# A change to a kernel

A Trainium2 kernel in Tile for eight cores. Each change is traced through the code before it is run; then its result is given, and at the end why.

## The inputs

From the reference program:

~~~python
kernel_name = 'mk_decoder_postln_d1_seqx_r4_f5e23c'
~~~

The reference program's inputs, by name, type and shape, before any split over the cores:

~~~text
x: bfloat16 [2, 1024, 256]
ctx_1024: bfloat16 [2, 77, 256]
mask_Bx1xSxS2_fk0: bfloat16 [2, 1, 1024, 77]
L0_attn_Wq: bfloat16 [256, 256]
L0_attn_bq: bfloat16 [256]
L0_attn_Wk: bfloat16 [256, 256]
L0_attn_bk: bfloat16 [256]
L0_attn_Wv: bfloat16 [256, 256]
L0_attn_bv: bfloat16 [256]
L0_attn_Wp: bfloat16 [256, 256]
L0_attn_bp: bfloat16 [256]
L0_xattn_Wq: bfloat16 [256, 256]
L0_xattn_bq: bfloat16 [256]
L0_xattn_Wk: bfloat16 [256, 256]
L0_xattn_bk: bfloat16 [256]
L0_xattn_Wv: bfloat16 [256, 256]
L0_xattn_bv: bfloat16 [256]
L0_xattn_Wo: bfloat16 [256, 256]
L0_xattn_bo: bfloat16 [256]
L0_ffn_Wg: bfloat16 [256, 8]
L0_ffn_W1: bfloat16 [8, 256, 512]
L0_ffn_b1: bfloat16 [8, 512]
L0_ffn_W2: bfloat16 [8, 512, 256]
L0_ffn_b2: bfloat16 [8, 256]
~~~

## The kernel

This version passes the check below. Lines that stand in the diff are not repeated here, as marked.

~~~python
import math
import concourse.bass as bass
import concourse.tile as tile
from concourse import mybir
from concourse.masks import make_identity
from concourse.kernels.custom_comms.mesh import tile_mesh_allgather_device
BF = mybir.dt.bfloat16
F32 = mybir.dt.float32
ALU = mybir.AluOpType
ACTF = mybir.ActivationFunctionType
AX = mybir.AxisListType
PSUM = bass.MemoryType.PSUM
EPS = 1e-5
def input_shard_spec():
    return {
        "x": ("core_a", None, None),
        "ctx_1024": ("core_a", None, None),
        "mask_Bx1xSxS2_fk0": ("core_a", None, ("core_b", "hbm"), None),
    }
def kernel(tc, ins, outs):
    nc = tc.nc
    x, ctx, msk = ins["x"], ins["ctx_1024"], ins["mask_Bx1xSxS2_fk0"]
    out = outs[0]
    from contextlib import ExitStack
# ... lines 25 to 53 stand in the diff
        ctxs = ctile([77, 256], BF, "ctxs")
        nc.sync.dma_start(out=ctxs[:], in_=ctx[0])
        ms = ctile([128, 2, 77], BF, "ms")
        nc.sync.dma_start(out=ms[:], in_=msk[0, 0].rearrange("(p j) k -> p j k", j=2))
        wg = ctile([128, 2, 8], BF, "wg")
        nc.sync.dma_start(out=wg[:], in_=ins["L0_ffn_Wg"].rearrange("(cb p) e -> p cb e", p=128))
        b2 = ctile([8, 256], BF, "b2")
        nc.sync.dma_start(out=b2[:], in_=ins["L0_ffn_b2"][:, :])
# ... lines 62 to 74 stand in the diff
        nc.gpsimd.affine_select(out=hmask[:], in_=hmask[:], pattern=[[16, 8]], compare_op=ALU.is_ge, fill=0.0, base=15, channel_multiplier=-1)
        hmaskf = ctile([128, 8, 128], BF, "hmaskf")
# ... lines 77 to 327 stand in the diff
~~~

## The check

Each version is built for the chip and then run in the instruction-level simulator with its race detector on. The run must end, and the outputs must be finite and agree with the reference within bounds. A version can fail by a data race, a semaphore race, a deadlock, NaN or inf, wrong values, a read of memory that it has not written, or a refusal by the build. The simulator fills memory that was never written with NaN and refuses most reads of bytes that still belong to an earlier tile. Tile gives a tile its slot at its first write; tiles of one tag take their slots in the order in which the code first writes them, while other ready work may be reordered; a deadlock over slots is found when the kernel is built. The race detector takes semaphore waits and drains, with what follows from them, as order. Queue order serves between TensorE's matmuls and transposes, except in the row-tile case below; on another engine it does not order a compute instruction's write after an earlier compute instruction's read, whatever the distance. It also counts as data races, when nothing orders them, two engines on one PSUM bank and 32-partition quadrant, reads included; two matmuls from different row tiles of one tiling mode into one bank and quadrant; and two Pool instructions in which different Q7 cores both read or both write the same 16 partitions, the cores being counted from each operand's start partition. A wait on an engine's compute instruction covers its earlier compute instructions. Most reads of SBUF or PSUM bytes last written under another tensor's name are refused, padding included.

## Change 1, to the kernel above

~~~diff
--- before.py
+++ after.py
@@ -25,29 +25,48 @@
     with ExitStack() as es:
         cpool = es.enter_context(tc.tile_pool(name="const", bufs=1))
         wpool = es.enter_context(tc.tile_pool(name="work", bufs=2))
-        ppool = es.enter_context(tc.tile_pool(name="pexp", bufs=4))
+        ppool = es.enter_context(tc.tile_pool(name="pexp", bufs=6))
         scps = es.enter_context(tc.tile_pool(name="scps", bufs=2, space=PSUM))
-        mmps = es.enter_context(tc.tile_pool(name="mmps", bufs=2, space=PSUM))
-        yps_pool = es.enter_context(tc.tile_pool(name="yps", bufs=2, space=PSUM))
+        mmps = es.enter_context(tc.tile_pool(name="mmps", bufs=3, space=PSUM))
+        yps_pool = es.enter_context(tc.tile_pool(name="yps", bufs=1, space=PSUM))
         def ctile(shape, dt, name):
             return cpool.tile(shape, dt, name=name, tag=name)
-        pid = nc.sync.partition_id()
-        X = ctile([128, 8, 256], BF, "X")
-        nc.sync.dma_start(out=X[:], in_=x[0].rearrange("(p j) c -> p j c", j=8))
+        def mm_bf(shape, name="tp"):
+            return mmps.tile(shape, BF, name=name, tag="mm")
+        def mm_f(shape, name="mmf"):
+            return mmps.tile(shape, F32, name=name, tag="mm")
+        vcopy = nc.vector.tensor_copy
+        acopy = nc.scalar.copy
+        dummy = ctile([128, 512], BF, "dummy")
+        nc.vector.memset(dummy[:].bitcast(mybir.dt.uint32), 0)
+        for _ in range(2):
+            dps = scps.tile([128, 2, 512], F32, name="sc", tag="sc")
+            for i in range(4):
+                nc.tensor.matmul(dps[:, i % 2, :], lhsT=dummy[:, 0:128], rhs=dummy[:], start=True, stop=True)
         W = {}
         def loadw(eng, key, name):
             W[name] = ctile([128, 2, 256], BF, "W_" + name)
             eng.dma_start(out=W[name][:], in_=ins[key].rearrange("(ob p) c -> p ob c", p=128))
+        xT = ctile([128, 2, 8, 128], BF, "xT")
+        for cb in range(2):
+            nc.sync.dma_start(out=xT[:, cb].rearrange("p a b -> p (a b)"), in_=x[0][:, cb * 128:(cb + 1) * 128], transpose=True)
         loadw(nc.scalar, "L0_attn_Wk", "k")
+        loadw(nc.scalar, "L0_attn_Wq", "q")
+        pid = nc.gpsimd.partition_id()
         xo = ctile([128, 2, 256], BF, "xo")
         base = (pid % 4) * 256
-        nc.sync.dma_start(out=xo[:], in_=x[0, bass.ds(base, 256), :].rearrange("(p j) c -> p j c", j=2))
-        loadw(nc.scalar, "L0_attn_Wq", "q")
-        loadw(nc.sync, "L0_attn_Wv", "v")
+        nc.gpsimd.dma_start(out=xo[:], in_=x[0, bass.ds(base, 256), :].rearrange("(p j) c -> p j c", j=2))
+        ident = ctile([128, 128], BF, "ident")
+        make_identity(nc, ident[:])
+        loadw(nc.scalar, "L0_attn_Wv", "v")
         brow = ctile([44, 128], BF, "brow")
-        for i, k in enumerate(["L0_attn_bq", "L0_attn_bk", "L0_attn_bv", "L0_xattn_bq", "L0_xattn_bk", "L0_xattn_bv"]):
-            nc.gpsimd.dma_start(out=brow[2 * i:2 * i + 2, :], in_=ins[k].rearrange("(r p) -> r p", p=128))
-        nc.gpsimd.dma_start(out=brow[12:44, :], in_=ins["L0_ffn_b1"].rearrange("e (hb p) -> (e hb) p", p=128))
+        def lb(i, k):
+            nc.sync.dma_start(out=brow[2 * i:2 * i + 2, :], in_=ins[k].rearrange("(r p) -> r p", p=128))
+        lb(0, "L0_attn_bq")
+        lb(1, "L0_attn_bk")
+        for i, k in enumerate(["L0_attn_bv", "L0_xattn_bq", "L0_xattn_bk", "L0_xattn_bv"]):
+            lb(2 + i, k)
+        nc.sync.dma_start(out=brow[12:44, :], in_=ins["L0_ffn_b1"].rearrange("e (hb p) -> (e hb) p", p=128))
         loadw(nc.sync, "L0_attn_Wp", "p")
         for n in "qkvo":
             loadw(nc.sync, "L0_xattn_W" + n, "x" + n)
@@ -62,13 +81,11 @@
         bpr = ctile([128, 2, 256], BF, "bpr")
         nc.sync.dma_start(out=bpr[:, 0, :], in_=ins["L0_attn_bp"][:].partition_broadcast(128))
         nc.sync.dma_start(out=bpr[:, 1, :], in_=ins["L0_xattn_bo"][:].partition_broadcast(128))
-        w1 = ctile([128, 8, 2, 512], BF, "w1")
-        w2 = ctile([128, 8, 4, 256], BF, "w2")
+        w1 = [ctile([128, 2, 512], BF, f"w1_{e}") for e in range(8)]
+        w2 = [ctile([128, 4, 256], BF, f"w2_{e}") for e in range(8)]
         for e in range(8):
-            nc.sync.dma_start(out=w1[:, e], in_=ins["L0_ffn_W1"][e].rearrange("(cb p) h -> p cb h", p=128))
-            nc.sync.dma_start(out=w2[:, e], in_=ins["L0_ffn_W2"][e].rearrange("(hb p) d -> p hb d", p=128))
-        ident = ctile([128, 128], BF, "ident")
-        make_identity(nc, ident[:])
+            nc.sync.dma_start(out=w1[e][:], in_=ins["L0_ffn_W1"][e].rearrange("(cb p) h -> p cb h", p=128))
+            nc.sync.dma_start(out=w2[e][:], in_=ins["L0_ffn_W2"][e].rearrange("(hb p) d -> p hb d", p=128))
         hmask = ctile([128, 8], BF, "hmask")
         nc.gpsimd.memset(hmask[:], 1.0)
         nc.gpsimd.affine_select(out=hmask[:], in_=hmask[:], pattern=[[-16, 8]], compare_op=ALU.is_ge, fill=0.0, base=0, channel_multiplier=1)
@@ -77,251 +94,345 @@
         nc.gpsimd.tensor_copy(hmaskf[:], hmask[:].unsqueeze(2).to_broadcast([128, 8, 128]))
         nhalf = ctile([128, 1], F32, "nhalf")
         nc.gpsimd.memset(nhalf[:], -0.5)
-        def mm_bf(shape, name="tp"):
-            return mmps.tile(shape, BF, name=name, tag="mm")
-        def mm_f(shape, name="mmf"):
-            return mmps.tile(shape, F32, name=name, tag="mm")
+        V = [ctile([128, 16, 17], BF, f"V{j}") for j in range(8)]
+        for j in range(8):
+            nc.gpsimd.memset(V[j][:, :, 16:17], 1.0)
         def transpose_blocks(dst, srcs, eng, kp=128):
             ps = mm_bf([128, len(srcs), kp + kp % 2])
             for i, s in enumerate(srcs):
                 nc.tensor.transpose(ps[:, i, :kp], s, ident[:kp, :kp])
             eng(dst, ps[:, :, :kp])
-        vcopy = nc.vector.tensor_copy
-        acopy = nc.scalar.copy
-        sg, alpha, wT = {}, {}, {}
-        def prep_bin(n):
-            sg[n] = ctile([128, 2, 256], BF, "sg_" + n)
-            nc.scalar.activation(sg[n][:], W[n][:], ACTF.Sign)
-            alpha[n] = ctile([128, 2], F32, "alpha_" + n)
-            nc.vector.tensor_reduce(alpha[n][:], W[n][:], op=ALU.add, axis=AX.X, apply_absolute_value=True)
-            sc = {"q": 0.25 / 256.0}.get(n, 1.0 / 256.0)
-            nc.vector.tensor_scalar(alpha[n][:], alpha[n][:], sc, None, ALU.mult)
-            src = sg[n]
-            if n in "vp":
-                src = ctile([128, 2, 256], BF, "sb_" + n)
-                for ob in range(2):
-                    nc.vector.tensor_scalar(src[:, ob], sg[n][:, ob], alpha[n][:, ob:ob + 1], None, ALU.mult)
-            return src
+        def flat(ap):
+            return ap.rearrange("p b o -> p (b o)")
+        asum, wT = {}, {}
         def prep_T(n, src, eng):
             wT[n] = ctile([128, 2, 2, 128], BF, "wT_" + n)
             transpose_blocks(wT[n][:].rearrange("p a b o -> p (a b) o"),
                              [src[:, ob, cb * 128:(cb + 1) * 128] for cb in range(2) for ob in range(2)], eng)
-        bT = ctile([128, 44], F32, "bT")
-        bTps = mm_bf([128, 44])
-        nc.tensor.transpose(bTps[:], brow[:], ident[:44, :44])
-        vcopy(bT[:], bTps[:])
-        bqs = ctile([128, 4], F32, "bqs")
-        nc.vector.tensor_scalar(bqs[:, 0:2], bT[:, 0:2], 0.25, None, ALU.mult)
-        nc.vector.tensor_scalar(bqs[:, 2:4], bT[:, 6:8], 0.25, None, ALU.mult)
-        xT = ctile([128, 2, 8, 128], BF, "xT")
-        for cb in range(2):
-            for jh in range(2):
-                transpose_blocks(xT[:, cb, jh * 4:(jh + 1) * 4, :],
-                                 [X[:, jh * 4 + j, cb * 128:(cb + 1) * 128] for j in range(4)], vcopy)
-        prep_T("k", prep_bin("k"), vcopy)
-        KT = ctile([128, 2, 1024], BF, "KT")
-        for G in range(2):
-            for nh in range(2):
-                ps = mm_f([128, 512])
-                for cb in range(2):
-                    nc.tensor.matmul(ps[:], lhsT=wT["k"][:, cb, G, :], rhs=xT[:, cb, nh * 4:(nh + 1) * 4, :].rearrange("p a b -> p (a b)"),
-                                     start=cb == 0, stop=cb == 1)
-                nc.vector.tensor_scalar(KT[:, G, nh * 512:(nh + 1) * 512], ps[:], alpha["k"][:, G:G + 1], bT[:, 2 + G:3 + G], ALU.mult, ALU.add)
-        prep_T("q", prep_bin("q"), vcopy)
+        def scaled(f):
+            return lambda o, i: nc.vector.tensor_scalar(o, i, f, None, ALU.mult)
+        def sign_of(n):
+            sg = ctile([128, 2, 256], BF, "sg_" + n)
+            nc.scalar.activation(sg[:], W[n][:], ACTF.Sign)
+            return sg
+        def abs_rows(n):
+            asum[n] = ctile([128, 2], F32, "asum_" + n)
+            nc.vector.tensor_reduce(asum[n][:], W[n][:], op=ALU.add, axis=AX.X, apply_absolute_value=True)
+        def scale_rows(n, sg):
+            sb = ctile([128, 2, 256], BF, "sb_" + n)
+            for ob in range(2):
+                nc.vector.tensor_scalar(sb[:, ob], sg[:, ob], asum[n][:, ob:ob + 1], 1.0 / 256.0, ALU.mult, ALU.mult)
+            return sb
+        sgk = sign_of("k")
+        sgq = sign_of("q")
+        prep_T("k", sgk, scaled(1.0 / 256.0))
+        abs_rows("k")
         xoT = ctile([128, 2, 2, 128], BF, "xoT")
         transpose_blocks(xoT[:].rearrange("p a b o -> p (a b) o"),
                          [xo[:, j, cb * 128:(cb + 1) * 128] for cb in range(2) for j in range(2)], vcopy)
-        def q_blocks(qT_in, wname, scale, bias, j, tag):
-            res = []
-            for G in range(2):
-                ps = mm_f([128, 128])
-                for cb in range(2):
-                    nc.tensor.matmul(ps[:], lhsT=wT[wname][:, cb, G, :], rhs=qT_in[cb], start=cb == 0, stop=cb == 1)
-                qt = wpool.tile([128, 128], BF, name="qt", tag="qt")
-                nc.vector.tensor_scalar(qt[:], ps[:], scale[G], bias[G], ALU.mult, ALU.add)
-                qb = wpool.tile([128, 8, 128], BF, name="qblk", tag=f"{tag}{G}")
-                nc.vector.tensor_tensor(qb[:], qt[:].unsqueeze(1).to_broadcast([128, 8, 128]), hmaskf[:], ALU.mult)
-                res.append(qb)
-            return res
-        Qb = [q_blocks([xoT[:, cb, j, :] for cb in range(2)], "q",
-                       [alpha["q"][:, G:G + 1] for G in range(2)], [bqs[:, G:G + 1] for G in range(2)], j, f"qa{j}")
-              for j in range(2)]
-        prep_T("v", prep_bin("v"), vcopy)
-        V = ctile([128, 8, 16, 17], BF, "V")
-        nc.gpsimd.memset(V[:, :, :, 16:17], 1.0)
-        for j in range(8):
-            ps = mm_f([128, 256])
-            for cb in range(2):
-                nc.tensor.matmul(ps[:], lhsT=xT[:, cb, j, :], rhs=wT["v"][:, cb].rearrange("p b o -> p (b o)"), start=cb == 0, stop=cb == 1)
-            vcopy(V[:, j, :, 0:16], ps[:].rearrange("p (h d) -> p h d", d=16))
-        def attention(qblk, kT, v, nkb, kp, yps, em=None, shift=0.0):
-            first = True
+        prep_T("q", sgq, scaled(0.25 / 256.0))
+        abs_rows("q")
+        bT = ctile([128, 44], F32, "bT")
+        bTps = mm_bf([128, 4])
+        nc.tensor.transpose(bTps[:], brow[0:4, :], ident[:4, :4])
+        nc.vector.tensor_scalar(bT[:, 0:2], bTps[:, 0:2], 0.25, None, ALU.mult)
+        vcopy(bT[:, 2:4], bTps[:, 2:4])
+        KT = [[ctile([128, 512], BF, f"KT{G}{nh}") for nh in range(2)] for G in range(2)]
+        def k_proj(G, nh, act):
+            ps = mm_f([128, 512])
+            for cb in range(2):
+                nc.tensor.matmul(ps[:], lhsT=wT["k"][:, cb, G, :], rhs=flat(xT[:, cb, nh * 4:(nh + 1) * 4, :]), start=cb == 0, stop=cb == 1)
+            if act:
+                nc.scalar.activation(KT[G][nh][:], ps[:], ACTF.Identity, scale=asum["k"][:, G:G + 1], bias=bT[:, 2 + G:3 + G])
+            else:
+                nc.vector.tensor_scalar(KT[G][nh][:], ps[:], asum["k"][:, G:G + 1], bT[:, 2 + G:3 + G], ALU.mult, ALU.add)
+        Qb = [[None, None], [None, None]]
+        qts = {}
+        def q_proj(G):
+            ps = mm_f([128, 2, 128])
+            for cb in range(2):
+                nc.tensor.matmul(ps[:].rearrange("p a b -> p (a b)"), lhsT=wT["q"][:, cb, G, :], rhs=flat(xoT[:, cb]), start=cb == 0, stop=cb == 1)
+            qts[G] = ctile([128, 2, 128], BF, f"qt{G}")
+            nc.vector.tensor_scalar(qts[G][:], ps[:], asum["q"][:, G:G + 1], bT[:, G:G + 1], ALU.mult, ALU.add)
+        def q_mask(G, j):
+            Qb[j][G] = ctile([128, 8, 128], BF, f"qblk{j}{G}")
+            nc.vector.tensor_tensor(Qb[j][G][:], qts[G][:, j].unsqueeze(1).to_broadcast([128, 8, 128]), hmaskf[:], ALU.mult)
+        k_proj(0, 0, True)
+        q_proj(0)
+        q_mask(0, 0)
+        k_proj(0, 1, True)
+        def attention(qblk, kT, v, nkb, yps, shift, lag):
+            pend = []
+            started = []
+            def pv():
+                P, G, kb = pend.pop(0)
+                for h in range(8):
+                    nc.tensor.matmul(yps[:, G * 8 + h, :], lhsT=P[:, h, :], rhs=v(kb, G * 8 + h), start=not started, stop=kb == nkb - 1, skip_group_check=True)
+                    started.append(1)
             for G in range(2):
                 for kb in range(nkb):
                     ps = scps.tile([128, 8, 128], F32, name="sc", tag="sc")
                     for hf in range(2):
-                        nc.tensor.matmul(ps[:kp, hf * 4:(hf + 1) * 4, :], lhsT=kT(G, kb), rhs=qblk[G][:, hf * 4:(hf + 1) * 4, :], start=True, stop=True)
+                        nc.tensor.matmul(ps[:, hf * 4:(hf + 1) * 4, :], lhsT=kT(G, kb), rhs=qblk[G][:, hf * 4:(hf + 1) * 4, :], start=True, stop=True)
                     P = ppool.tile([128, 8, 128], BF, name="P", tag="P")
-                    nc.scalar.activation(P[:kp], ps[:kp], ACTF.Exp, bias=-shift)
-                    if em is not None:
-                        P2 = ppool.tile([128, 8, 128], BF, name="P2", tag="P2", bufs=2)
-                        nc.vector.tensor_tensor(P2[:kp], P[:kp], em.unsqueeze(1).to_broadcast([kp, 8, 128]), ALU.mult)
-                        P = P2
-                    for h in range(8):
-                        nc.tensor.matmul(yps[:, G * 8 + h, :], lhsT=P[:kp, h, :], rhs=v(kb, G * 8 + h), start=first, stop=kb == nkb - 1, skip_group_check=True)
-                        first = False
-        yps = []
-        for j in range(2):
+                    nc.scalar.activation(P[:], ps[:], ACTF.Exp, bias=-shift)
+                    pend.append((P, G, kb))
+                    if len(pend) > lag:
+                        pv()
+                    yield
+            while pend:
+                pv()
+        def self_attention(j):
             t = yps_pool.tile([128, 16, 17], F32, name="yps", tag="yps")
-            yps.append(t)
-            attention(Qb[j], lambda G, kb: KT[:, G, kb * 128:(kb + 1) * 128], lambda kb, h: V[:, kb, h, :], 8, 128, t, shift=40.0)
-            if j == 0:
-                prep_T("p", prep_bin("p"), vcopy)
-                for n in ("xq", "xk", "xv", "xo"):
-                    prep_T(n, W[n], vcopy)
-                bb = ctile([128, 2, 128, 2], BF, "bb")
-                biasP = ctile([128, 2, 256], F32, "biasP")
-                for i, (bi, wn) in enumerate([(4, "p"), (10, "xo")]):
-                    for cb in range(2):
-                        nc.vector.tensor_copy(bb[:, cb, :, i], bT[:, bi + cb:bi + cb + 1].to_broadcast([128, 128]))
-                    ps = mm_f([128, 256])
-                    for cb in range(2):
-                        nc.tensor.matmul(ps[:], lhsT=bb[:, cb, :, i], rhs=wT[wn][:, cb].rearrange("p b o -> p (b o)"), start=cb == 0, stop=cb == 1)
-                    nc.vector.tensor_tensor(biasP[:, i, :], ps[:], bpr[:, i, :], ALU.add)
-                xr = ctile([128, 2, 256], F32, "xr")
-                for jj in range(2):
-                    nc.gpsimd.tensor_tensor(xr[:, jj], xo[:, jj], biasP[:, 0], ALU.add)
-                cT = ctile([128, 2, 77], BF, "cT")
-                transpose_blocks(cT[:], [ctxs[:, cb * 128:(cb + 1) * 128] for cb in range(2)], vcopy, kp=77)
-                K2 = ctile([128, 2, 77], BF, "K2")
-                for G in range(2):
-                    ps = mm_f([128, 77])
-                    for cb in range(2):
-                        nc.tensor.matmul(ps[:], lhsT=wT["xk"][:, cb, G, :], rhs=cT[:, cb, :], start=cb == 0, stop=cb == 1)
-                    nc.vector.tensor_scalar(K2[:, G], ps[:], bT[:, 8 + G:9 + G], None, ALU.add)
-                V2 = ctile([77, 16, 17], BF, "V2")
-                nc.gpsimd.memset(V2[:, :, 16:17], 1.0)
-                ps = mm_f([77, 256])
+            yps[j] = t
+            yield from attention(Qb[j], lambda G, kb: KT[G][kb // 4][:, (kb % 4) * 128:(kb % 4 + 1) * 128], lambda kb, h: V[kb][:, h, :], 8, t, 40.0, 1)
+            yield
+        yps = [None, None]
+        S = {}
+        def v_proj(j):
+            ps = mm_f([128, 256])
+            for cb in range(2):
+                nc.tensor.matmul(ps[:], lhsT=xT[:, cb, j, :], rhs=flat(wT["v"][:, cb]), start=cb == 0, stop=cb == 1)
+            vcopy(V[j][:, :, 0:16], ps[:].rearrange("p (h d) -> p h d", d=16))
+        def side():
+            abs_rows("v")
+            prep_T("v", scale_rows("v", sign_of("v")), vcopy)
+            for j in range(8):
+                v_proj(j)
+            yield
+            q_proj(1)
+            q_mask(1, 0)
+            k_proj(1, 0, False)
+            yield
+            k_proj(1, 1, False)
+            yield
+            q_mask(0, 1)
+            q_mask(1, 1)
+            yield
+        def side2():
+            ps = mm_bf([128, 44])
+            nc.tensor.transpose(ps[:], brow[:], ident[:44, :44])
+            vcopy(bT[:, 4:44], ps[:, 4:44])
+            abs_rows("p")
+            prep_T("p", scale_rows("p", sign_of("p")), vcopy)
+            yield
+            for n in ("xk", "xv"):
+                prep_T(n, W[n], vcopy)
+            yield
+            cT = ctile([128, 2, 77], BF, "cT")
+            transpose_blocks(cT[:], [ctxs[:, cb * 128:(cb + 1) * 128] for cb in range(2)], vcopy, kp=77)
+            K2 = ctile([128, 2, 77], BF, "K2")
+            K2b = ctile([128, 2, 8, 77], BF, "K2b")
+            for G in range(2):
+                ps = mm_f([128, 77])
                 for cb in range(2):
-                    nc.tensor.matmul(ps[:], lhsT=cT[:, cb, :], rhs=wT["xv"][:, cb].rearrange("p b o -> p (b o)"), start=cb == 0, stop=cb == 1)
-                vcopy(V2[:, :, 0:16], ps[:].rearrange("p (h d) -> p h d", d=16))
-                mmin = ctile([128, 2], F32, "mmin")
-                nc.vector.tensor_reduce(mmin[:], ms[:], op=ALU.min, axis=AX.X)
-                md = ctile([128, 2, 77], F32, "md")
-                emq = ctile([128, 2, 77], BF, "emq")
-                for jj in range(2):
-                    nc.vector.tensor_scalar(md[:, jj], ms[:, jj], mmin[:, jj:jj + 1], None, ALU.subtract)
-                nc.scalar.activation(emq[:], md[:], ACTF.Exp, scale=-1e6)
-                emT = ctile([77, 2, 128], BF, "emT")
-                ps = mm_bf([77, 2, 128])
-                for jj in range(2):
-                    nc.tensor.transpose(ps[:, jj, :], emq[:, jj, :], ident[:])
-                vcopy(emT[:], ps[:])
+                    nc.tensor.matmul(ps[:], lhsT=wT["xk"][:, cb, G, :], rhs=cT[:, cb, :], start=cb == 0, stop=cb == 1)
+                nc.vector.tensor_scalar(K2[:, G], ps[:], bT[:, 8 + G:9 + G], 0.25, ALU.add, ALU.mult)
+                nc.vector.tensor_tensor(K2b[:, G], K2[:, G].unsqueeze(1).to_broadcast([128, 8, 77]), hmaskf[:, :, :77], ALU.mult)
+            S["K2b"] = K2b
+            yield
+            V2 = ctile([77, 16, 17], BF, "V2")
+            nc.gpsimd.memset(V2[:, :, 16:17], 1.0)
+            ps = mm_f([77, 256])
+            for cb in range(2):
+                nc.tensor.matmul(ps[:], lhsT=cT[:, cb, :], rhs=flat(wT["xv"][:, cb]), start=cb == 0, stop=cb == 1)
+            vcopy(V2[:, :, 0:16], ps[:].rearrange("p (h d) -> p h d", d=16))
+            S["V2"] = V2
+            yield
+            for n in ("xq", "xo"):
+                prep_T(n, W[n], vcopy)
+            yield
+            biasP = ctile([128, 2, 256], F32, "biasP")
+            for i, (bi, wn) in enumerate([(4, "p"), (10, "xo")]):
+                bb = ctile([128, 2, 128], BF, f"bb{i}")
+                for cb in range(2):
+                    nc.vector.tensor_copy(bb[:, cb, :], bT[:, bi + cb:bi + cb + 1].to_broadcast([128, 128]))
+                ps = mm_f([128, 256])
+                for cb in range(2):
+                    nc.tensor.matmul(ps[:], lhsT=bb[:, cb, :], rhs=flat(wT[wn][:, cb]), start=cb == 0, stop=cb == 1)
+                nc.vector.tensor_tensor(biasP[:, i, :], ps[:], bpr[:, i, :], ALU.add)
+            xr = ctile([128, 2, 256], F32, "xr")
+            for jj in range(2):
+                nc.gpsimd.tensor_tensor(xr[:, jj], xo[:, jj], biasP[:, 0], ALU.add)
+            S["biasP"], S["xr"] = biasP, xr
+            yield
+            mmin = ctile([128, 2], F32, "mmin")
+            nc.vector.tensor_reduce(mmin[:], ms[:], op=ALU.min, axis=AX.X)
+            md = ctile([128, 2, 77], F32, "md")
+            emq = ctile([128, 2, 77], BF, "emq")
+            for jj in range(2):
+                nc.vector.tensor_scalar(md[:, jj], ms[:, jj], mmin[:, jj:jj + 1], None, ALU.subtract)
+            nc.scalar.activation(emq[:], md[:], ACTF.Exp, scale=-1e6)
+            emT = ctile([77, 2, 128], BF, "emT")
+            ps = mm_bf([77, 2, 128])
+            for jj in range(2):
+                nc.tensor.transpose(ps[:, jj, :], emq[:, jj, :], ident[:])
+            vcopy(emT[:], ps[:])
+            S["emT"] = emT
+            yield
+        def wt(shape, dt, name, **kw):
+            return wpool.tile(shape, dt, name=name, tag=name, **kw)
         def layernorm(z, outs_):
-            st = wpool.tile([128, 6], F32, name="bst", tag="bst")
+            st = wt([128, 6], F32, "bst")
             nc.vector.bn_stats(st[:], z)
-            mv = wpool.tile([128, 2], F32, name="bmv", tag="bmv")
+            mv = wt([128, 2], F32, "bmv")
             nc.vector.bn_aggr(mv[:], st[:])
-            ve = wpool.tile([128, 1], F32, name="bve", tag="bve")
+            ve = wt([128, 1], F32, "bve")
             nc.vector.tensor_scalar(ve[:], mv[:, 1:2], EPS, None, ALU.add)
-            rs = wpool.tile([128, 1], F32, name="brs", tag="brs")
+            rs = wt([128, 1], F32, "brs")
             nc.gpsimd.tensor_tensor(rs[:], ve[:], nhalf[:], ALU.pow)
             for o in outs_:
                 nc.vector.tensor_scalar(o, z, mv[:, 0:1], rs[:], ALU.subtract, ALU.mult)
-        def norm_heads(yp, tag):
-            rd = wpool.tile([128, 16, 1], F32, name="rd", tag="rd")
+        def norm_heads(yp):
+            rd = wt([128, 16, 1], F32, "rd")
             nc.vector.reciprocal(rd[:], yp[:, :, 16:17])
-            yn = wpool.tile([128, 16, 16], BF, name="yn", tag="yn")
+            yn = wt([128, 16, 16], BF, "yn")
             nc.vector.tensor_tensor(yn[:], yp[:, :, 0:16], rd[:].to_broadcast([128, 16, 16]), ALU.mult)
             return yn[:].rearrange("p h d -> p (h d)")
         def toT(src, tag):
-            t = wpool.tile([128, 2, 128], BF, name="tT", tag=tag)
+            t = wt([128, 2, 128], BF, tag)
             transpose_blocks(t[:], [src[:, cb * 128:(cb + 1) * 128] for cb in range(2)], vcopy)
             return t
-        oall = ctile([128, 2, 256], BF, "oall")
-        for j in range(2):
-            yn = norm_heads(yps[j], "a")
+        x2s, x2Ts, gates, accs = [None] * 2, [None] * 2, [None] * 2, [None] * 2
+        def post(j):
+            yn = norm_heads(yps[j])
+            yield
             yT = toT(yn, "yT")
+            yield
             ps = mm_f([128, 256])
             for cb in range(2):
-                nc.tensor.matmul(ps[:], lhsT=yT[:, cb, :], rhs=wT["p"][:, cb].rearrange("p b o -> p (b o)"), start=cb == 0, stop=cb == 1)
-            z = wpool.tile([128, 256], F32, name="z", tag="z")
-            nc.vector.tensor_tensor(z[:], ps[:], xr[:, j], ALU.add)
-            x1 = wpool.tile([128, 256], F32, name="x1", tag="x1")
-            x1b = wpool.tile([128, 256], BF, name="x1b", tag="x1b")
+                nc.tensor.matmul(ps[:], lhsT=yT[:, cb, :], rhs=flat(wT["p"][:, cb]), start=cb == 0, stop=cb == 1)
+            z = wt([128, 256], F32, "z")
+            nc.vector.tensor_tensor(z[:], ps[:], S["xr"][:, j], ALU.add)
+            x1 = wt([128, 256], F32, "x1")
+            x1b = wt([128, 256], BF, "x1b")
             layernorm(z[:], [x1b[:], x1[:]])
+            yield
+            yield
             x1T = toT(x1b, "x1T")
-            xr1 = wpool.tile([128, 256], F32, name="xr1", tag="xr1")
-            nc.gpsimd.tensor_tensor(xr1[:], x1[:], biasP[:, 1], ALU.add)
-            q2 = q_blocks([x1T[:, cb, :] for cb in range(2)], "xq", [0.25, 0.25], [bqs[:, 2 + G:3 + G] for G in range(2)], j, "q2")
-            y2 = yps_pool.tile([128, 16, 17], F32, name="y2", tag="yps")
-            attention(q2, lambda G, kb: K2[:, G], lambda kb, h: V2[:, h, :], 1, 77, y2, em=emT[:, j, :])
-            y2n = norm_heads(y2, "x")
-            y2T = toT(y2n, "y2T")
+            xr1 = wt([128, 256], F32, "xr1")
+            nc.gpsimd.tensor_tensor(xr1[:], x1[:], S["biasP"][:, 1], ALU.add)
+            yield
+            ps = mm_f([128, 2, 128])
+            for G in range(2):
+                for cb in range(2):
+                    nc.tensor.matmul(ps[:, G, :], lhsT=wT["xq"][:, cb, G, :], rhs=x1T[:, cb, :], start=cb == 0 and G == 0, stop=cb == 1, skip_group_check=True)
+            q2 = wt([128, 2, 128], BF, "q2")
+            nc.vector.tensor_tensor(q2[:], ps[:], bT[:, 6:8].unsqueeze(2).to_broadcast([128, 2, 128]), ALU.add)
+            yield
+            y2 = mm_f([128, 16, 17], "y2")
+            first = True
+            for G in range(2):
+                sp = scps.tile([128, 8, 128], F32, name="sc", tag="sc")
+                for h in range(8):
+                    nc.tensor.matmul(sp[:77, h, :], lhsT=S["K2b"][:, G, h, :], rhs=q2[:, G, :], start=h % 4 == 0, stop=True, skip_group_check=True)
+                P = ppool.tile([128, 8, 128], BF, name="P", tag="P")
+                nc.scalar.activation(P[:77], sp[:77], ACTF.Exp)
+                P2 = ppool.tile([128, 8, 128], BF, name="P2", tag="P2", bufs=2)
+                nc.vector.tensor_tensor(P2[:77], P[:77], S["emT"][:, j].unsqueeze(1).to_broadcast([77, 8, 128]), ALU.mult)
+                for h in range(8):
+                    nc.tensor.matmul(y2[:, G * 8 + h, :], lhsT=P2[:77, h, :], rhs=S["V2"][:, G * 8 + h, :], start=first, stop=True, skip_group_check=True)
+                    first = False
+                yield
+            y2n = norm_heads(y2)
+            yield
+            y2T = toT(y2n, "yT")
+            yield
             ps = mm_f([128, 256])
             for cb in range(2):
-                nc.tensor.matmul(ps[:], lhsT=y2T[:, cb, :], rhs=wT["xo"][:, cb].rearrange("p b o -> p (b o)"), start=cb == 0, stop=cb == 1)
-            z2 = wpool.tile([128, 256], F32, name="z2", tag="z2")
+                nc.tensor.matmul(ps[:], lhsT=y2T[:, cb, :], rhs=flat(wT["xo"][:, cb]), start=cb == 0, stop=cb == 1)
+            z2 = wt([128, 256], F32, "z")
             nc.vector.tensor_tensor(z2[:], ps[:], xr1[:], ALU.add)
-            x2 = wpool.tile([128, 256], F32, name="x2", tag="x2")
-            x2b = wpool.tile([128, 256], BF, name="x2b", tag="x2b")
+            x2 = wt([128, 256], F32, "x2")
+            x2b = wt([128, 256], BF, "x2b")
             layernorm(z2[:], [x2b[:], x2[:]])
+            yield
+            yield
             x2T = toT(x2b, "x2T")
+            x2Ts[j] = x2T
+            yield
             lps = mm_f([128, 8])
             for cb in range(2):
                 nc.tensor.matmul(lps[:], lhsT=x2T[:, cb, :], rhs=wg[:, cb, :], start=cb == 0, stop=cb == 1)
-            lg = wpool.tile([128, 8], F32, name="lg", tag="lg")
+            lg = wt([128, 8], F32, "lg")
             vcopy(lg[:], lps[:])
-            mx = wpool.tile([128, 8], F32, name="mx", tag="mx")
+            mx = wt([128, 8], F32, "mx")
             nc.vector.max(out=mx[:], in_=lg[:])
-            nm = wpool.tile([128, 1], F32, name="nm", tag="nm")
+            nm = wt([128, 1], F32, "nm")
             nc.vector.tensor_scalar(nm[:], mx[:, 0:1], -1.0, None, ALU.mult)
-            top2 = wpool.tile([128, 8], F32, name="top2", tag="top2")
-            nc.vector.memset(top2[:, 2:8], 3e38)
+            top2 = wt([128, 8], F32, "top2")
+            nc.gpsimd.memset(top2[:, 2:8], 3e38)
             vcopy(top2[:, 0:2], mx[:, 0:2])
-            rep = wpool.tile([128, 8], F32, name="rep", tag="rep")
+            rep = wt([128, 8], F32, "rep")
             nc.vector.match_replace(out=rep[:], in_to_replace=top2[:], in_values=lg[:], imm_value=-3e38)
-            sel = wpool.tile([128, 8], F32, name="sel", tag="sel")
+            sel = wt([128, 8], F32, "sel")
             nc.vector.tensor_tensor(sel[:], rep[:], lg[:], ALU.not_equal)
-            pe = wpool.tile([128, 8], F32, name="pe", tag="pe")
+            yield
+            pe = wt([128, 8], F32, "pe")
             nc.scalar.activation(pe[:], lg[:], ACTF.Exp, bias=nm[:])
-            sp = wpool.tile([128, 8], F32, name="sp", tag="sp")
-            ssum = wpool.tile([128, 1], F32, name="ssum", tag="ssum")
+            sp = wt([128, 8], F32, "sp")
+            ssum = wt([128, 1], F32, "ssum")
             nc.vector.tensor_tensor(sp[:], pe[:], sel[:], ALU.mult)
             nc.vector.tensor_reduce(ssum[:], sp[:], op=ALU.add, axis=AX.X)
             nc.vector.reciprocal(ssum[:], ssum[:])
-            gate = wpool.tile([128, 8], F32, name="gate", tag="gate")
+            gate = wt([128, 8], F32, "gate")
             nc.vector.tensor_scalar(gate[:], sp[:], ssum[:], None, ALU.mult)
-            gateb = wpool.tile([128, 8], BF, name="gateb", tag="gateb")
+            gateb = wt([128, 8], BF, "gateb")
             vcopy(gateb[:], gate[:])
+            gates[j] = gate
+            yield
             gps = mm_bf([8, 128])
             nc.tensor.transpose(gps[:], gateb[:], ident[:])
-            gT = wpool.tile([8, 128], BF, name="gT", tag="gT")
+            gT = wt([8, 128], BF, "gT")
             vcopy(gT[:], gps[:])
             bps = mm_f([128, 256])
             nc.tensor.matmul(bps[:], lhsT=gT[:], rhs=b2[:], start=True, stop=True)
-            acc = wpool.tile([128, 256], F32, name="acc", tag="acc0")
+            acc = wt([128, 256], F32, f"acc0_{j}")
             nc.vector.tensor_tensor(acc[:], bps[:], x2[:], ALU.add)
+            accs[j] = acc
+            yield
+        def moe(j):
             for e in range(8):
-                hT = wpool.tile([128, 4, 128], BF, name="hT", tag="hT", bufs=3)
-                hps = mm_f([128, 4, 128])
-                for hb in range(4):
-                    for cb in range(2):
-                        nc.tensor.matmul(hps[:, hb, :], lhsT=w1[:, e, cb, hb * 128:(hb + 1) * 128], rhs=x2T[:, cb, :],
-                                         start=(hb == 0 and cb == 0), stop=cb == 1, skip_group_check=True)
-                for hb in range(4):
-                    b = bT[:, 12 + e * 4 + hb:13 + e * 4 + hb]
-                    if hb % 2 == 0:
-                        nc.vector.tensor_scalar(hT[:, hb], hps[:, hb], b, 0.0, ALU.add, ALU.max)
-                    else:
-                        nc.scalar.activation(hT[:, hb], hps[:, hb], ACTF.Relu, bias=b)
+                hps = scps.tile([128, 2, 512], F32, name="sc", tag="sc")
+                for b in range(2):
+                    for i in range(2):
+                        hb = 2 * b + i
+                        for cb in range(2):
+                            nc.tensor.matmul(hps[:, b, i * 128:(i + 1) * 128], lhsT=w1[e][:, cb, hb * 128:(hb + 1) * 128], rhs=x2Ts[j][:, cb, :],
+                                             start=(i == 0 and cb == 0), stop=cb == 1, skip_group_check=True)
+                hT = [wt([128, 2, 128], BF, f"hT{b}", bufs=3) for b in range(2)]
+                for i in range(2):
+                    ba = bT[:, 12 + e * 4 + i:13 + e * 4 + i]
+                    bd = bT[:, 14 + e * 4 + i:15 + e * 4 + i]
+                    nc.scalar.activation(hT[0][:, i], hps[:, 0, i * 128:(i + 1) * 128], ACTF.Relu, bias=ba)
+                    nc.vector.tensor_scalar(hT[1][:, i], hps[:, 1, i * 128:(i + 1) * 128], bd, 0.0, ALU.add, ALU.max)
+                yield
                 yp = mm_f([128, 256])
                 for hb in range(4):
-                    nc.tensor.matmul(yp[:], lhsT=hT[:, hb], rhs=w2[:, e, hb, :], start=hb == 0, stop=hb == 3)
-                nacc = wpool.tile([128, 256], F32, name="acc", tag=f"acc{(e + 1) % 2}")
-                nc.vector.scalar_tensor_tensor(nacc[:], yp[:], gate[:, e:e + 1], acc[:], ALU.mult, ALU.add)
-                acc = nacc
-            layernorm(acc[:], [oall[:, j, :]])
-        every = ctile([128, 8, 512], BF, "every")
-        tile_mesh_allgather_device(tc, every[:], oall[:].rearrange("p a b -> p (a b)"), "R p f -> S p R f", replica_groups=[list(range(8))])
-        nc.sync.dma_start(out=out.rearrange("b t c -> (b t c)").rearrange("(r p f) -> p r f", r=8, p=128), in_=every[:])
+                    nc.tensor.matmul(yp[:], lhsT=hT[hb // 2][:, hb % 2], rhs=w2[e][:, hb, :], start=hb == 0, stop=hb == 3)
+                nacc = wt([128, 256], F32, f"acc{(e + 1) % 2}_{j}")
+                nc.vector.scalar_tensor_tensor(nacc[:], yp[:], gates[j][:, e:e + 1], accs[j][:], ALU.mult, ALU.add)
+                accs[j] = nacc
+                yield
+        def finish(j):
+            o = ctile([128, 256], BF, f"o{j}")
+            layernorm(accs[j][:], [o[:]])
+            ev = ctile([128, 8, 256], BF, f"every{j}")
+            tile_mesh_allgather_device(tc, ev[:], o[:], "R p f -> S p R f", replica_groups=[list(range(8))])
+            dst = out.rearrange("b t c -> (b t c)").rearrange("(r p j f) -> p r j f", r=8, p=128, j=2)
+            nc.sync.dma_start(out=dst[:, :, j, :], in_=ev[:])
+        def run(g):
+            for _ in g:
+                pass
+        def weave(main, other, k=1):
+            for _ in main:
+                for _ in range(k):
+                    next(other, None)
+            run(other)
+        from itertools import chain as ichain
+        weave(self_attention(0), ichain(side(), side2()))
+        weave(self_attention(1), post(0))
+        weave(post(1), moe(0))
+        finish(0)
+        run(moe(1))
+        finish(1)
~~~

### Trace

1. Hunks in order.
 - Hunk 1: `pexp` 4→6, `mmps` 2→3, `yps` 2→1; a zeroed `dummy` with eight warm-up matmuls into tag `sc`; `xT` loaded by two transposing DMAs on sync, `X` removed; `partition_id` and the `xo` load move to gpsimd; bias rows go to sync through `lb`.
 - Hunk 2: `w1` and `w2` split per expert.
 - Hunk 3: `V`, `KT`, `bb`, `hT` split; scaling redistributed; attention, `side`, `side2` and `post` become generators; cross-attention masks keys instead of queries; the MoE hidden tile moves to `sc`; one gather per `j`.

2. PSUM total. An `sc` tile is `[128, 2, 512]` fp32, or `[128, 8, 128]`: 4 KiB, two banks, so two slots take 4. `mm` takes 3 and `yps` 1. The sum is 8 of 8 banks. The largest `mm` tile is `[128, 512]` fp32, exactly 2 KiB; `y2` has 16·17·4 = 1088 bytes. It fits.

3. Warm-up. `dummy` is written whole through a uint32 view: 256 words, 1024 bytes on an aligned tile. Each matmul writes one bank (`dps[:, i % 2, :]`); i=0 and i=2 write the same bank, both on TensorE with a full row tile. Nobody reads `dps`. Its slots are rewritten by attention before `Exp` reads them.

4. Token order in `xT`. Formerly token = 8p+j; now the source `x[0][:, cb*128:(cb+1)*128]` is [1024, 128] and the destination is [128, 1024], so block a, column b is token 128a+b. `KT[G][kb // 4]` columns `(kb % 4) * 128` hold tokens 128kb onward, and `V[kb]` comes from `xT[:, cb, j, :]` with j=kb, the same tokens. Self-attention has no mask, so the key order does not matter. `xo` and `ms` both keep "(p j)". The DMA is bf16, HWDGE, into SBUF, with 1024 rows and 128 columns, which meets the Trainium skill's DMA transpose conditions. Both transposes are on one stream (sync), so the two-stream corruption does not arise; Tile itself serializes transposes against remote sends.

5. Dynamic load. `pid` now comes from gpsimd and the DMA using `base` is issued from gpsimd, so register and user share an engine.

6. Biases. Rows: bq 0-1, bk 2-3, then `lb(2 + i, k)` gives bv 4-5, xbq 6-7, xbk 8-9, xbv 10-11, b1 12-43. The first transpose takes `brow[0:4]` and fills `bT[:, 0:4]`, with bq times 0.25. `side2` fills `bT[:, 4:44]`. Are columns 4 and above read earlier in the code? The self-attention projections read only `bT[:, G]` and `bT[:, 2 + G]`. All later readers follow that write.

7. Scaling. k: sign/256, then `asum` and the bias. 1/256 is exact in bf16. q: 0.25/256, then `asum` and 0.25·bq, equal to the old expression. v and p: `asum`·1/256 multiplied into the sign rows, as before. Cross: K2 = (k+bk)·0.25 with q+bq unscaled, the same product. `Identity` with [128,1] scale and bias is an ordinary ScalarE form.

8. Is anything woven in used before it exists? Main trip 1 (G=0, kb=0) needs `KT00` and `Qb[0][0]`, made before the weave. pend=1 is not above lag 1, so no PV. `side` trip 1 then makes all of `V`. Main trip 2 runs PV for kb=0. `side` trips 2 and 3 create `Qb[0][1]`, `KT10`, `KT11`; main needs them from trip 9 on. `side` trip 4 makes `Qb[1]`. There are 4+7 side trips against 17 main yields, and `run(other)` drains any rest. Therefore every `S` entry exists before `post(0)`.

9. Can `yps` with one slot deadlock? In the second weave main trip 1 calls `yps_pool.tile` and emits only scores and `Exp`. `post(0)` trip 1 then emits both reads of `yps[0]` in `norm_heads`. Main trip 2 emits the first PV write into the new tile, which takes the slot only now. Release precedes first write in code order. The lag of one is what closes this.

10. The self-attention accumulator. `start=not started` is true for G=0, kb=0, h=0 only; the bank's bits clear, heads 1-15 overwrite on first touch and add thereafter. Each head has its own 17 columns.

11. Cross-attention banks. `sp[:77, h, :]` is 512 bytes; h=0 starts bank 0 and h=4 starts bank 1. 77 rows cover quadrants 0-2, whose bits are cleared by those starts, so h=1-3 and 5-7 overwrite. `K2b` is [128, 77] per head, masked by `hmaskf[:, :, :77]`, which zeroes the other heads' channels in the contraction. For `q2`, only G=0, cb=0 starts; G=1, cb=0 finds clear bits and overwrites. `y2` starts once and writes each column group once. Only rows 0-76 of `sp`, `P` and `P2` are read.

12. Slot life with three `mm` buffers. `y2` lives across two yields of `post(1)`; moe(0) gives at most one `yp` in that interval, fully consumed by its own `scalar_tensor_tensor`. Two slots of three. `P` holds at most two pending plus one from `post`, against six. `hT0` and `hT1` have three each and live over one yield. `x2T` and `gate` need two, one per j, and `bufs=2` supplies that; `acc0_j` and `acc1_j` are separate tags per j.

13. MoE indices. hb = 2b+i, and each bank has its own start at i=0, cb=0. ScalarE reads bank 0 with bias 12+4e+i; VectorE reads bank 1 with 14+4e+i, which is hb=2+i. At e=7, i=1: columns 41 and 43, the last ones. The engines are on different banks, so no `PSUM_COLLISION` arises; the Trainium skill makes bank × quadrant the unit. `hT[hb // 2][:, hb % 2]` matches.

14. GpSimd operands. `top2[:, 2:8]` memset, the `V` ones and `xr` are SBUF and start at partition 0, so each core keeps its own 16 partitions. No new Pool instruction touches PSUM.

15. Output. Old row layout: r, p, then 512 = (j f). `dst[:, :, j, :]` is [128, 8, 256], matching `ev`. The two stores write disjoint halves. `o0`, `o1`, `every0`, `every1` have their own tags with one buffer each, so neither gather overwrites the other's data. Whether two calls of `tile_mesh_allgather_device` keep their semaphores apart lies in the helper's unseen body; the printed lines show separate buffers and calls made in the same order on every core.

16. Weighing. Space grows by a few KiB for `dummy`, `K2b` and `P` slots, far below the limit. No fault was found. The riskiest new access is the first write of the second `yps` tile over the single slot; `if len(pend) > lag` closes it by putting `norm_heads(yps[0])` ahead. The remaining doubt is the doubled gather and the builder's treatment of the transposing DMA. The forecast is a pass.

Verdict before the run: it passes the check (chance of passing: 82 in 100).

### Result

The version passed the check.

## Why change 1 passed

A near version read memory that it had not written, or went out of bounds:

~~~text
concourse.bass_interp.WorkerFailure: Worker process crashed during simulation: 1 (exit code 1), 2 (exit code 1), 3 (exit code 1), 4 (exit code 1), 5 (exit code 1), 6 (exit code 1), 7 (exit code 1), 8 (exit code 1)
Worker 1 raised RuntimeError: Attempt to read data for sbuf tensor V0_211 (id: 43) accessed memory that's partially uninitialized
(The other workers' errors are in this exception's `raised`, and on stderr.)
~~~

From that version to this one:

~~~diff
--- before.py
+++ after.py
@@ -162,6 +162,12 @@
         q_mask(0, 0)
         k_proj(0, 1, True)
-        def attention(qblk, kT, v, nkb, yps, shift):
-            first = True
+        def attention(qblk, kT, v, nkb, yps, shift, lag):
+            pend = []
+            started = []
+            def pv():
+                P, G, kb = pend.pop(0)
+                for h in range(8):
+                    nc.tensor.matmul(yps[:, G * 8 + h, :], lhsT=P[:, h, :], rhs=v(kb, G * 8 + h), start=not started, stop=kb == nkb - 1, skip_group_check=True)
+                    started.append(1)
             for G in range(2):
                 for kb in range(nkb):
@@ -171,12 +177,14 @@
                     P = ppool.tile([128, 8, 128], BF, name="P", tag="P")
                     nc.scalar.activation(P[:], ps[:], ACTF.Exp, bias=-shift)
-                    for h in range(8):
-                        nc.tensor.matmul(yps[:, G * 8 + h, :], lhsT=P[:, h, :], rhs=v(kb, G * 8 + h), start=first, stop=kb == nkb - 1, skip_group_check=True)
-                        first = False
+                    pend.append((P, G, kb))
+                    if len(pend) > lag:
+                        pv()
                     yield
+            while pend:
+                pv()
         def self_attention(j):
             t = yps_pool.tile([128, 16, 17], F32, name="yps", tag="yps")
             yps[j] = t
-            yield from attention(Qb[j], lambda G, kb: KT[G][kb // 4][:, (kb % 4) * 128:(kb % 4 + 1) * 128], lambda kb, h: V[kb][:, h, :], 8, t, 40.0)
+            yield from attention(Qb[j], lambda G, kb: KT[G][kb // 4][:, (kb % 4) * 128:(kb % 4 + 1) * 128], lambda kb, h: V[kb][:, h, :], 8, t, 40.0, 1)
             yield
         yps = [None, None]
~~~

The first weave is the delicate place. `weave` takes one trip of `self_attention(0)` before the first trip of `side()`, and only that `side()` trip runs `v_proj(j)`, whose `vcopy(V[j][:, :, 0:16], ...)` fills the value columns. Before it, `V[j]` holds only the ones from `nc.gpsimd.memset(V[j][:, :, 16:17], 1.0)`.

With lag 1, main trip 1 appends `(P, 0, 0)`, so `if len(pend) > lag:` is 1 > 1 and no `pv()` is emitted. `side()` trip 1 then writes all eight `V` tiles. Main trip 2 makes `pend` two long and emits the first read, `rhs=v(kb, G * 8 + h)` with kb = 0.

The near version emitted its eight PV matmuls inside trip 1, ahead of every `v_proj`. Its message names `V0_211`, "partially uninitialized", which fits one written column of 17 per head. The message does not name the reader; it is likely the PV matmul of head 0.

The deciding rule comes from the code and the checker: Tile takes dependencies from the order in which the code emits accesses, so a read emitted before its writer does not wait for that writer and finds unwritten bytes. Here generator trip order is emission order.

On a chip. No chip run of this version is shown, and a pass in the simulator leaves that open.

The trace in hindsight. The forecast was right. Step 8 decided it: no PV in trip 1, all of `V` made in `side` trip 1, the first PV in trip 2.

Step 9 is false in "The lag of one is what closes this". The near version has no lag, its diff leaves the `yps` pool alone, and it still built and reached simulation. The reads in `norm_heads(yps[0])` do not depend on the later PV, so they can be scheduled first.

Step 16 repeats that reason, and its "Space grows by a few KiB" is false. `dummy`, `K2b` and two `P` slots add 7584 bytes and the accumulators 4096, while `X` and the query blocks give back 20480.

Step 15 rested on the helper's unseen body; the pass settles that doubt, and the transposing load's, for the build and the simulator only.

To carry over. When straight-line code becomes woven generators, write out the first trip of each and check that everything a consumer reads of a tile has its write emitted before that read, not merely one column of it.
